# A change to a kernel

A Trainium2 kernel in raw Bass. Each change is traced through the code before it is run; then its result is given, and at the end why.

## The inputs

From the reference program:

~~~python
kernel_name = 'mk_gps_d1_gnn_r32_85af66'
~~~

The reference program's inputs, by name, type and shape:

~~~text
x: float32 [3125, 256]
src: int32 [50000]
dst: int32 [50000]
L0_gnn_W1: float32 [256, 128]
L0_gnn_b1: float32 [128]
L0_gnn_W2: float32 [128, 256]
L0_gnn_b2: float32 [256]
L0_mix_t: float32 [4]
L0_mix_w_qkv: float32 [256, 384]
L0_mix_mem_kv: float32 [2, 4, 32, 4]
L0_mix_w_out: float32 [128, 256]
L0_mix_b_out: float32 [256]
L0_mix_g_out: float32 [256]
L0_mix_g_pre: float32 [256]
L0_ffn_router_w: float32 [8, 256]
L0_ffn_w1: float32 [8, 256, 256]
L0_ffn_b1: float32 [8, 256]
L0_ffn_w2: float32 [8, 256, 256]
L0_ffn_b2: float32 [8, 256]
~~~

## The kernel

This version passes the check below. Parts that the changes do not touch are left out, as marked.

~~~python
from contextlib import ExitStack
import concourse.bass as bass
from concourse import mybir
ALU = mybir.AluOpType
ACT = mybir.ActivationFunctionType
AX = mybir.AxisListType
F32 = mybir.dt.float32
BF16 = mybir.dt.bfloat16
F16 = mybir.dt.float16
F32R = mybir.dt.float32r
I32 = mybir.dt.int32
P = 128
NODES, DIM, HID, EDGES = 3125, 256, 128, 50000
HEADS, HEAD_DIM, MEM = 4, 32, 4
EXPERTS = 8
W = 5
PT = 125
# ... lines 18 to 24 left out
CH = STEPS // P
KEYS = SLOTS * W
# ... lines 27 to 32 left out
BUFFERS = 2
SPILLED = CH - BUFFERS
FIRST_ORDER = [*range(CH - 1, -1, -1)]
SECOND_ORDER = [1, 0, *range(BUFFERS, CH)]
# ... lines 37 to 69 left out
        self.eng, self.sem, self.n, self.base = eng, sem, 0, 0
# ... lines 71 to 80 left out
def gps_layer(nc, x, src, dst, gnn_w1, gnn_b1, gnn_w2, gnn_b2, w_qkv, mem_kv, w_out, b_out, g_out,
              g_pre, router_w, moe_w1, moe_b1, moe_w2, moe_b2, out):
    ctx = ExitStack()
    with ctx:
        def sb(name, shape, dt, scope=ctx):
            return scope.enter_context(nc.sbuf_tensor(name, shape, dt))
        def sem(name):
            return ctx.enter_context(nc.semaphore(name))
        psA, psB, psC, psD = (ctx.enter_context(nc.psum_tensor(f"ps{n}", [P, 1024], F32)) for n in "ABCD")
# ... lines 90 to 98 left out
        with ExitStack() as st:
            places = sb("places", [P, STEPS // PAIR, 2, PAIR], BF16, st)
            brow, key = places[:, :, 0, :], places[:, :, 1, :]
        with ExitStack() as st:
# ... lines 103 to 109 left out
            ctxT = sb("ctxT", [P, P], F32, st)
        sb("places_area", [P, PLACES_BYTES], mybir.dt.uint8)
        ones_row = sb("ones_row", [1, P], F32)
        hs_max = sb("hs_max", [P, C + 1], F32)
        top_hs = sb("top_hs", [1, 8], F32)
        b1_max = sb("b1_max", [P, 1], F32)
        scale = sb("scale", [P, 2, 2], F32)
        b1_all = sb("b1_all", [P, HID], F32)
        w2g = sb("w2g", [P, DIM], F32)
        stats = sb("stats", [P, SLOTS, 6], F32)
        mv = sb("mv", [P, SLOTS, 2], F32)
        rstd = sb("rstd", [P, SLOTS], F32)
        acc_scale = sb("acc_scale", [P, 2, SLOTS], F32)
        small = sb("small", [P, 4, SLOTS], F32)
        mnorm = sb("mnorm", [P, SLOTS], F32)
        xnorm = sb("xnorm", [P, SLOTS], F32)
        wr = sb("wr", [P, 2, EXPERTS], F32)
        eb1 = sb("eb1", [P, 2 * EXPERTS], F32)
        zeros = sb("zeros", [P, ZERO_RUN], F32)
        mem_v = sb("mem_v", [P, MEM], F32)
        mem_k = sb("mem_k", [P, MEM], F32)
        kmax_col = sb("kmax_col", [P, 2], F32)
        zinv = sb("zinv", [P, 1], F32)
        until_experts = ExitStack()
        hs = sb("hs", [P, SLOTS, HID], F32, until_experts)
        sel = sb("sel", [P, CH, WINDOWS], F16, until_experts)
        PARTS_BYTES = 2 * CH * W * HID * 2
        BOTH_BYTES = 2 * 2 * HID * 4
        SUMS_BYTES = PARTS_BYTES + W * HID * 4 + W * P * 4 + BOTH_BYTES
        COUNTS_BYTES = KEYS * P * 2
        HOT_BYTES = 2 * UNIT * 2 * P * 2
        HS2_BYTES = SLOTS * 2 * HID * 2
        COUNTS_AT = SUMS_BYTES + HS2_BYTES + HOT_BYTES
        with ExitStack() as st:
            used = 0
            def early(name, shape, dt):
                nonlocal used
                size = {F32: 4, I32: 4, F16: 2, BF16: 2}[dt]
                for n in shape[1:]:
                    size *= n
                used += size
                return sb(name, shape, dt, st)
            def up_to(offset, name):
                nonlocal used
                assert used <= offset, (name, used, offset)
                if used < offset:
                    sb(f"before_{name}", [P, (offset - used) // 2], F16, st)
                used = offset
# ... lines 158 to 182 left out
            q_key = early("q_key", [P, TCH, P], F16)
            outside = early("outside", [P, STEPS], BF16)
            r_in = early("r_in", [P, STEPS], BF16)
            iota_s = early("iota_s", [P, STEPS], F16)
            tile_at = early("tile_at", [P, TCH, STEPS], F16)
            up_to(COUNTS_AT, "counts")
            e_dst = early("e_dst", [P, TCH, P], I32)
            e_src = early("e_src", [P, TCH, P], I32)
            dst_w = early("dst_w", [P, TCH, P], I32)
            src_w = early("src_w", [P, TCH, P], I32)
            src_c = early("src_c", [P, TCH, P], I32)
            src_d = early("src_d", [P, TCH, P], F32)
            dist = early("dist", [P, TCH, STEPS], F16)
            r_hot = early("r_hot", [P, W, STEPS], BF16)
            up_to(COUNTS_AT + COUNTS_BYTES, "second_counts")
            xn = early("xn", [P, SLOTS, DIM], F32)
            up_to(COUNTS_AT + 2 * COUNTS_BYTES, "qkv")
            qkv = early("qkv", [P, SLOTS, QKV + 1], F32)
            mix = qkv[:, :, HID:QKV]
        with ExitStack() as st:
            part2 = sb("part2", [P, 2, CH, W * HID], F16, st)
# ... lines 204 to 210 stand in the diff
                qT = sb("qT", [P, 2, 4 * PT], F32, late)
# ... lines 212 to 217 stand in the diff
        until_experts.close()
        slots = nc.dram_tensor("expert_slots", [EXPERTS * REGION + SLOT, ROW], F32).ap()
        expert_out = nc.dram_tensor("expert_out", [2 * NODES, DIM], F32).ap()
        kept = nc.dram_tensor("kept_counts", [SPILLED, P, P * KEYS], F16).ap()
        HS_SEL_BYTES = SLOTS * HID * 4 + CH * WINDOWS * 2 + 16
        with ExitStack() as st:
            w1_now = sb("w1_now", [P, 2, 2, 2, DIM], F32R, st)
            xs = sb("xs", [P, X_BUFS, 2, ROW], F32, st)
            sb("before_xT_hi", [P, HS_SEL_BYTES - 2 * 4 * DIM * 4 - X_BUFS * 2 * ROW * 4], mybir.dt.uint8, st)
            xT_hi = sb("xT_hi", [P, 2, 2, SLOT], F32R, st)
            g_sb = sb("g_sb", [P, 2, 2, SLOT], F32, st)
            h_hi = sb("h_hi", [P, 2, 2, SLOT], F32R, st)
            h_lo = sb("h_lo", [P, 2, 2, SLOT], F32R, st)
            y_first = sb("y_first", [P, 3, 2, DIM], F32, st)
            sb("before_b2", [P, SUMS_BYTES - 4 * 4 * SLOT * 4 - 3 * 2 * DIM * 4], mybir.dt.uint8, st)
            b2_rows = sb("b2_rows", [P, EXPERTS, DIM], F32, st)
            xT_lo = sb("xT_lo", [P, 2, 2, SLOT], F32R, st)
            sb("before_w", [P, HS2_BYTES - EXPERTS * DIM * 4 - 4 * SLOT * 4], mybir.dt.uint8, st)
            with ExitStack() as raw:
                w_raw = sb("w_raw", [P, 2, 2, EXPERTS, 2, DIM], F32, raw)
            with ExitStack() as last:
# ... lines 239 to 247 left out
            before = sb("before", [P, P], BF16, st)
# ... lines 249 to 382 left out
        in_b2 = sem("in_b2")
        b2_added = sem("b2_added")
        w1_now_ok = sem("w1_now_ok")
        gate_row_ok = sem("gate_row_ok")
        gate_ok = sem("gate_ok")
        upped = sem("upped")
        down = sem("down")
        y_ok = sem("y_ok")
        returned = [sem(f"returned{b}") for b in range(Y_BUFS)]
        back_in = [sem(f"back_in{c}") for c in range(C)]
        out_ready = sem("out_ready")
        acc_tok_ok = sem("acc_tok_ok")
        first_back_ok = sem("first_back_ok")
        merged = sem("merged")
        merge_used = sem("merge_used")
        hs_ok = sem("hs_ok")
        hs_high_ok = sem("hs_high_ok")
        hs_low_ok = sem("hs_low_ok")
        max_ok = sem("max_ok")
        max_in = sem("max_in")
        pow_ok = sem("pow_ok")
# ... lines 404 to 414 stand in the diff
        DOWN_WIDE = 8
        def logits_of(c):
            return (psD if c == C - 1 else psC)[0:PT, 768:768 + W * EXPERTS]
        def ranks_of(c):
            return (psD if c == C - 1 else psC)[0:PT, 832:832 + W * EXPERTS]
        def total_of(s):
            return (psD if s == STAGES - 1 else psC)[0:1, 896:896 + EXPERTS]
        def y_of(t):
            return (y_first, y_second)[t % Y_BUFS // 3][:, t % 3]
        def down_out(t, q):
            at = 512 * q if t < DOWN_WIDE else 512 * (t % 2)
            return (psC if t < DOWN_WIDE or q == 0 else psD)[:, at:at + DIM]
        NODE_ORDER = (4, 0, 1, 2, 3)
        def w2_out(c, d):
            if c == C - 1:
                return psD[0:PT, DIM * d:DIM * d + DIM] if d < 4 else psC[0:PT, 0:DIM]
            return psA[0:PT, DIM * d:DIM * d + DIM] if d < 4 else psD[0:PT, 640:640 + DIM]
        def mix_bank(pair):
            return (psA[:, 0:512], psA[:, 512:1024], psD[:, 0:512])[pair % 3]
        x_v = x.rearrange("(c p m) f -> p c (m f)", p=PT, m=W)
        acc_v = acc[:, :, :].rearrange("p (c m) f -> p c (m f)", m=W)
# ... lines 436 to 444 left out
        def _(sp):
# ... lines 446 to 459 left out
            for g, (c0, c1) in enumerate(X_GROUPS):
                for lo, hi in ((0, 112), (112, PT)):
                    sp.dma_start(acc_v[lo:hi, c0:c1], x_v[lo:hi, c0:c1]).then_inc(in_x[g], 16)
            loads = [
# ... lines 464 to 467 left out
                (w2g[:, :], gnn_w2),
# ... lines 469 to 476 left out
            for to, frm in loads:
                sp.dma_start(to, frm).then_inc(in_w, 16)
            assert len(loads) == 12
            sp.wait_ge(zeros_ok, 1)
            for g in range(len(X_GROUPS)):
                sp.wait_ge(in_x[g], 32)
            def clear(piece):
                at, size = ZERO_PIECES[piece]
                sp.dma_start(slots[at:at + size, :].rearrange("(p s) f -> p (s f)", p=P).rearrange("p (a b) -> p a b", b=ZERO_RUN),
                             zeros[:, :].unsqueeze(1).to_broadcast([P, size * ROW // P // ZERO_RUN, ZERO_RUN])).then_inc(zeroed, 16)
            for piece in range(len(ZERO_PIECES) - SPILLED):
                clear(piece)
            for k in range(SPILLED):
                sp.wait_ge(counts_ok, UNITS * (k + 1))
                sp.dma_start(kept[k], counts[:, k % BUFFERS].rearrange("p s j -> p (s j)")).then_inc(kept_ok[k], 16)
                clear(len(ZERO_PIECES) - SPILLED + k)
            sp.wait_ge(built, 2 * UNITS * CH)
            sp.dma_start(wout[:, :], w_out).then_inc(in_late, 16)
            sp.dma_start(bout_all[:, :], b_out.rearrange("(a f) -> a f", a=1).to_broadcast([P, DIM])).then_inc(in_late, 16)
            for i in range(BUFFERS, CH):
                k = FIRST_ORDER.index(SECOND_ORDER[i])
# ... lines 498 to 504 stand in the diff
            for half in range(2):
                part = slice(EXPERTS // 2 * half, EXPERTS // 2 * half + EXPERTS // 2)
                sp.dma_start(w2_raw[:, part].rearrange("p e k f -> p (e k) f"), moe_w2[part].rearrange("e (k p) f -> p (e k) f", p=P)).then_inc(in_w2[half], 16)
            for n in range(MOE_TILES):
                if n in STAGE_AT:
                    s = STAGE_AT.index(n)
                    sp.wait_ge(table_ok, 2 * s + 2)
                    sp.wait_ge(spread[s], 16 * 2 * W * (STAGE_BLOCKS[s] if s == 0 else 1))
                if n == 2:
                    sp.wait_ge(merged, 2 * C)
                at = sp.value_load(tab_r[0:1, n:n + 1], min_val=0, max_val=EXPERTS * REGION)
                if n >= X_BUFS:
                    sp.wait_ge(slots_transposed, n - X_BUFS + 1)
                    sp.wait_ge(gate_ok, n - X_BUFS + 1)
                    sp.wait_ge(gate_row_ok, n - X_BUFS + 1)
                sp.dma_start(xs[:, n % X_BUFS], slots[bass.ds(at, SLOT), :].rearrange("(p q) f -> p q f", q=2)).then_inc(slots_in[n % X_BUFS], 16)
                if n == 2:
                    sp.dma_start(b2_rows[:, :, :].rearrange("p e f -> p (e f)"),
                                 moe_b2.rearrange("(a e) f -> a (e f)", a=1).to_broadcast([P, EXPERTS * DIM])).then_inc(in_b2, 16)
            for b in range(Y_BUFS):
                sp.wait_ge(returned[b], 32 * ((MOE_TILES - b + Y_BUFS - 1) // Y_BUFS))
# ... lines 526 to 579 left out
        def _(v):
# ... lines 581 to 591 left out
            v.scalar_tensor_tensor(t_sum[:], t_lo[:], -1.0, t_last[:], ALU.mult, ALU.subtract).then_inc(range_ok, 1)
            st.did(v.tensor_tensor(t_len[:], t_last[:], t_lo[:], ALU.subtract))
# ... lines 594 to 627 left out
            v.tensor_copy(brow, psD[:].rearrange("p (g s) -> p g s", s=PAIR)).then_inc(q_used, 1)
# ... lines 629 to 636 left out
            for n in range(SLOTS):
                v.tensor_scalar(xn[0:PT, n, :], acc[0:PT, n, :], mv[0:PT, n, 0:1], rstd[0:PT, n:n + 1],
                                ALU.subtract, ALU.mult).then_inc(xn_ok, 1)
# ... lines 640 to 654 left out
            st.did(v.tensor_tensor(w_of_s[:], s_of[:], psA[:, 0:CH], ALU.subtract))
# ... lines 656 to 667 left out
            def hot_unit(slot, unit):
                pairs = UNIT // PAIR
                column = P * FIRST_ORDER[unit // UNITS] + UNIT * (unit % UNITS)
# ... lines 671 to 680 left out
            def query_start(part):
# ... lines 682 to 684 left out
                v.tensor_tensor(q, q, rb, ALU.subtract).then_inc(q_sub, 1)
# ... lines 686 to 736 left out
            def make_scales():
# ... lines 738 to 755 left out
                st.did(v.tensor_scalar(bits[:, 6:8], bits[:, 2:4], float((14 - 7) << 23), None, ALU.subtract))
# ... lines 757 to 764 left out
            def hs_low(layer, c, n):
                v.wait_ge(hs_high_ok, n + 1)
                now = slice(W * c, W * c + W)
                v.scalar_tensor_tensor(hs2[0:PT, now, 1, :], hs[0:PT, now, :], scale[0:PT, 0, layer:layer + 1],
                                       hs2[0:PT, now, 0, :], ALU.mult, ALU.subtract).then_inc(hs_low_ok, 1)
# ... lines 770 to 784 left out
            def key_start():
                keys = qkv[0:PT, :, HID:2 * HID]
                v.wait_ge(kmax_spread, 1)
                v.tensor_tensor(keys, keys, psC[0:PT, 640:640 + HID].unsqueeze(1).to_broadcast([PT, SLOTS, HID]), ALU.subtract).then_inc(k_sub, 1)
                v.tensor_tensor(memkT[:], memkT[:], psC[0:MEM, 640:640 + HID], ALU.subtract).then_inc(k_sub, 1)
# ... lines 790 to 802 left out
            def wmix_take():
                v.wait_ge(wmix_in, 1)
                v.tensor_copy(wmix[:], psD[:, 0:DIM]).then_inc(wmix_ok, 1)
# ... lines 806 to 817 left out
            def sums_low(chunk, nth, g):
                v.wait_ge(sums_high_ok, SG * nth + g + 1)
                v.scalar_tensor_tensor(sum_part(1, chunk, g), sum_place(nth, g), 1.0 / P, sum_part(0, chunk, g),
                                       ALU.mult, ALU.subtract).then_inc(sums_low_ok, 1)
            def new_hs(n):
# ... lines 823 to 828 left out
                v.scalar_tensor_tensor(post_v, (psD, psA)[n % 2][0:PT, 0:W * HID].rearrange("p (d f) -> p d f", d=W), scale[0:PT, 1, 0:1],
# ... lines 830 to 837 left out
            for i in range(CH - 1):
                k = FIRST_ORDER[i]
                for r in range(UNITS):
# ... lines 841 to 844 left out
                    if r in due:
# ... lines 846 to 848 left out
                        elif i:
                            sums_low(FIRST_ORDER[i - 1], i - 1, SG - 1)
# ... lines 851 to 853 left out
            sums_low(FIRST_ORDER[CH - 2], CH - 2, SG - 1)
# ... lines 855 to 858 left out
            sums_low(FIRST_ORDER[CH - 1], CH - 1, 0)
            new_hs(2)
            new_hs(3)
            for g in range(1, SG):
                sums_add(CH - 1, g)
                sums_low(FIRST_ORDER[CH - 1], CH - 1, g)
# ... lines 865 to 871 left out
            def router(c):
# ... lines 873 to 880 left out
                v.tensor_tensor(gap[0:PT], top[0:PT, :, 1], top[0:PT, :, 0], ALU.subtract).then_inc(logit_ok, 1)
# ... lines 882 to 884 left out
                                           topi[0:PT, :, j:j + 1].to_broadcast([PT, W, EXPERTS]), ALU.is_equal))
                st.wait()
                v.tensor_tensor(member[0:PT], pick[0:PT, 0], pick[0:PT, 1], ALU.add).then_inc(member_ok, 1)
                v.wait_ge(prob_tanh, c + 1)
                for j in range(2):
                    st.did(v.tensor_scalar(share[0:PT, j], half_gap[0:PT], 0.5 - j, 0.5, ALU.mult, ALU.add))
                st.wait()
                st.did(v.tensor_tensor(picked[0:PT], pick[0:PT], share[0:PT].unsqueeze(3).to_broadcast([PT, 2, W, EXPERTS]), ALU.mult))
                v.scalar_tensor_tensor(rows[0:PT, c, :, DIM + EXPERTS:ROW], pick[0:PT, 1], float(NODES),
                                       row_of[0:PT, W * c:W * c + W].unsqueeze(2).to_broadcast([PT, W, EXPERTS]), ALU.mult, ALU.add).then_inc(weights_in_row, 1)
                st.wait()
                v.tensor_tensor(rows[0:PT, c, :, DIM:DIM + EXPERTS], picked[0:PT, 0], picked[0:PT, 1], ALU.add).then_inc(weights_in_row, 1)
            def slot_places(c):
                v.wait_ge(rank_in, c + 1)
                st.did(v.tensor_tensor(place_of[0:PT], ranks_of(c).rearrange("p (n e) -> p n e", e=EXPERTS),
                                       region_at[0:PT].unsqueeze(1).to_broadcast([PT, W, EXPERTS]), ALU.add))
                st.did(v.tensor_reduce(members[0:PT], member[0:PT].rearrange("p n e -> p e n"), AX.X, ALU.add))
                st.wait()
                v.tensor_tensor(passed[0:PT], passed[0:PT], members[0:PT], ALU.add).then_inc(members_ok, 1)
                st.did(v.tensor_tensor(picked[0:PT], pick[0:PT], place_of[0:PT].unsqueeze(1).to_broadcast([PT, 2, W, EXPERTS]), ALU.mult))
                st.wait()
# ... lines 906 to 911 stand in the diff
                    v.wait_ge(acc_mixed, SLOTS)
                else:
                    v.wait_ge(tok_ok, W * c)
                v.wait_ge(second_in, c + 2)
                for d in NODE_ORDER:
                    v.scalar_tensor_tensor(a[:, d, :], w2_out(c, d), second_scale[0:PT, W * c + d:W * c + d + 1], a[:, d, :],
                                           ALU.mult, ALU.add).then_inc(second_ok, 1)
            def second_stats(c):
                a = acc[0:PT, W * c:W * c + W, :]
                v.wait_ge(second_ok, W * (c + 1))
                for d in range(W):
                    st.did(v.bn_stats(stats[0:PT, d, :], a[:, d, :]))
                st.wait()
                for d in range(W):
                    st.did(v.bn_aggr(mv[0:PT, d, :], stats[0:PT, d, :]))
                st.wait()
                v.tensor_scalar(small[0:PT, 2, 0:W], mv[0:PT, 0:W, 1], 1e-5, None, ALU.add).then_inc(var_ok, 1)
            def token_scale(c):
                v.wait_ge(std_ok, c + 3)
                st.did(v.reciprocal(rstd[0:PT, 0:W], small[0:PT, 3, 0:W]))
                st.wait()
# ... lines 933 to 937 left out
            def sums_done(i, g):
                sums_add(CH + i, g)
                sums_low(SECOND_ORDER[i], CH + i, g)
# ... lines 941 to 969 left out
            take_mix(4)
            add_mix(3)
            sums_done(2, 2)
            take_mix(5)
            add_mix(4)
            take_mix(6)
            add_mix(5)
            sums_done(3, 0)
            add_mix(6)
            sums_done(3, 1)
            sums_done(3, 2)
            for g in range(SG):
                sums_done(4, g)
            v.wait_ge(acc_mixed, SLOTS)
            v.wait_ge(consts, CONSTS + 1)
            st.did(v.tensor_scalar(before[:], ident_row[:], ident_col[:], None, ALU.is_gt))
            st.did(v.tensor_scalar(all_ones[:], ident_row[:], 0.0, 1.0, ALU.mult, ALU.add))
            st.did(v.tensor_scalar(region_at[:], ident_row[:, 0:EXPERTS], float(REGION), None, ALU.mult))
            st.did(v.memset(passed[:], 0.0))
            st.did(v.tensor_tensor(upto[:], ident_row[0:1, 0:EXPERTS].unsqueeze(1).to_broadcast([1, EXPERTS, EXPERTS]),
                                   ident_row[0:1, 0:EXPERTS].unsqueeze(2).to_broadcast([1, EXPERTS, EXPERTS]), ALU.is_le))
# ... lines 991 to 998 stand in the diff
            sums_second(5, 0)
            token_scale(0)
            sums_done(5, 1)
            add_tokens(0)
            sums_done(5, 2)
            def total_read(s):
                v.wait_ge(total_in, s + 1)
                v.tensor_scalar(tiles_f[:], total_of(s), 1.0 / SLOT, 0.498 if s == STAGES - 1 else -0.498, ALU.mult, ALU.add).then_inc(total_used, 1)
            def table(s):
                quota = STAGE_AT[s + 1] - STAGE_AT[s]
                now = slice(STAGE_AT[s], STAGE_AT[s + 1])
                pe_, pn_, te_, tn_, ta_ = past_e[:, 0:quota], past_n[:, 0:quota], tile_e[:, 0:quota], tile_n[:, 0:quota], tile_at_r[:, 0:quota]
                v.wait_ge(total_used, s + 1)
                st.did(v.tensor_copy(tiles_i[:], tiles_f[:]))
                st.wait()
                st.did(v.tensor_copy(tiles_n[:], tiles_i[:]))
                st.wait()
                st.did(v.tensor_tensor(tiles_new[:], tiles_n[:], given[:, 0:EXPERTS], ALU.subtract))
                st.did(v.tensor_tensor(tiles_step[:], given[:, 1:EXPERTS + 1], tiles_n[:], ALU.subtract))
                st.wait()
                st.did(v.tensor_tensor(tiles_sq[:], upto[:], tiles_new[:, :].unsqueeze(1).to_broadcast([1, EXPERTS, EXPERTS]), ALU.mult))
# ... lines 1020 to 1024 left out
                st.did(v.tensor_tensor(taken[:], tiles_new[:], tiles_end[:], ALU.subtract))
                st.wait()
                st.did(v.tensor_reduce(te_, pe_, AX.X, ALU.add))
                st.did(v.tensor_tensor(pn_, pe_, tiles_step[:, :].unsqueeze(1).to_broadcast([1, quota, EXPERTS]), ALU.mult))
                st.did(v.tensor_scalar(taken[:], taken[:], float(quota), 0.0, ALU.add, ALU.max))
                st.wait()
                v.tensor_scalar(tab_e[:, now], te_, EXPERTS - 1.0, None, ALU.min).then_inc(table_ok, 1)
                st.did(v.tensor_reduce(tn_, pn_, AX.X, ALU.add))
                st.did(v.tensor_tensor(taken[:], taken[:], tiles_new[:], ALU.min))
                st.wait()
                st.did(v.scalar_tensor_tensor(tn_, ident_row[0:1, 0:quota], given[:, 0:1], tn_, ALU.add, ALU.add))
                st.did(v.tensor_scalar(ta_, te_, float(REGION), None, ALU.mult))
                st.wait()
                st.did(v.scalar_tensor_tensor(ta_, tn_, float(SLOT), ta_, ALU.mult, ALU.add))
                st.did(v.tensor_tensor(given[:, 0:EXPERTS], given[:, 0:EXPERTS], taken[:], ALU.add))
                st.wait()
                v.tensor_scalar(tab_r[:, now], ta_, float(EXPERTS * REGION), None, ALU.min).then_inc(table_ok, 1)
            def w1_low(half):
                part = slice(EXPERTS // 2 * half, EXPERTS // 2 * half + EXPERTS // 2)
                v.wait_ge(w_hi_ok, half + 1)
                v.tensor_tensor(w1_split[:, 0, part], w1_raw[:, part], w1_split[:, 1, part].bitcast(F32), ALU.subtract).then_inc(w_lo_ok, 1)
            def w2_low(half):
                part = slice(EXPERTS // 2 * half, EXPERTS // 2 * half + EXPERTS // 2)
# ... lines 1048 to 1059 stand in the diff
            second_stats(2)
            sums_add(CH + 6, 1)
            token_scale(2)
            sums_second(6, 1)
# ... lines 1064 to 1069 stand in the diff
            sums_add(CH + 7, 0)
            second_stats(3)
            sums_second(7, 0)
            token_scale(3)
            total_read(0)
            table(0)
# ... lines 1076 to 1081 stand in the diff
            second_adds(4)
            for t in range(-2, MOE_TILES):
                if t + 2 < MOE_TILES:
                    n = t + 2
                    v.wait_ge(slots_high_ok, n + 1)
                    if n >= 2:
                        v.wait_ge(upped, 2 * n - 2)
                    v.tensor_tensor(xT_lo[:, n % 2], psA[:, 512 * (n % 2):512 * (n % 2) + 512].rearrange("p (k s) -> p k s", k=2),
                                    xT_hi[:, n % 2].bitcast(F32), ALU.subtract).then_inc(slots_low_ok, 1)
                if t == -2:
                    second_stats(4)
                    token_scale(4)
                if t == -1:
                    w2_low(1)
                if t >= 0:
                    stage = stage_of(t)
                    if t in STAGE_AT:
                        v.wait_ge(table_ok, 2 * stage + 2)
                    e = v.value_load(tab_e[0:1, t:t + 1], min_val=0, max_val=EXPERTS - 1)
                    if t >= Y_BUFS:
                        v.wait_ge(returned[t % Y_BUFS], 32 * (t // Y_BUFS))
# ... lines 1103 to 1105 left out
                if 0 <= t + 1 < MOE_TILES:
                    n = t + 1
                    v.wait_ge(hidden_high_ok, n + 1)
                    v.tensor_tensor(h_lo[:, n % 2], g_sb[:, n % 2], h_hi[:, n % 2].bitcast(F32), ALU.subtract).then_inc(hidden_low_ok, 1)
# ... lines 1110 to 1141 left out
        def _(pe):
            pe.wait_ge(q_ready, 1)
            for q, ps in ((q_wt, psA), (q_r, psB), (q_key, psC), (q_b, psD)):
# ... lines 1145 to 1203 left out
            for n in range(SLOTS):
# ... lines 1205 to 1209 left out
                if n >= FIRST:
                    for j in range(2):
                        g = 2 * (n - FIRST) + j
                        build(g, j, (n - FIRST) % 2, (psA, psD)[(n - FIRST) % 2])
# ... lines 1214 to 1240 left out
            def mix_weights():
# ... lines 1242 to 1244 left out
                pe.matmul(psD[:, 0:DIM], ctxT[:], wout[:], start=True, stop=True).then_inc(wmix_in, 1)
            def q_transposes(g):
# ... lines 1247 to 1253 left out
                for t in range(tiles):
                    m = pe.transpose((psC, psD)[g % 2][:, 512 + PT * t:512 + PT * t + PT], qkv[0:PT, n0 + t, 0:HID], ident[0:PT, 0:PT])
# ... lines 1256 to 1268 left out
            SUM_LIST = [(g, a, d) for g, ds in enumerate(SUM_GROUPS) for a in range(SLOTS) for d in ds]
            BY_BLOCK = [(g, W * c + m, d) for c in BLOCK_ORDER for g, ds in enumerate(SUM_GROUPS) for m in range(W) for d in ds]
# ... lines 1271 to 1283 left out
            def merge(n):
                c, ps = BLOCK_ORDER[n], (psD, psA)[n % 2]
                pe.wait_ge(merge_used, max(n, 1))
                pe.wait_ge(sums_low_ok, SG * (FIRST_ORDER.index(chunks_of(c)[0]) + 1))
# ... lines 1288 to 1296 left out
            for k in range(CH - 1):
                due = 0
                for j in range(2 * UNITS):
                    g = 2 * UNITS * (k + 1) + j
                    if k == 0 and j == 4:
                        spread_scales()
                    build(g, j, j // 2 % 2, (psA, psD)[j // 2 % 2])
                    alone = FIRST_ALONE if k == 0 else 0
                    if j == alone:
                        pe.wait_ge(counts_ok, UNITS * (k + 1))
                    while (2 * UNITS - alone) * due < (len(SUM_LIST) - 6) * (j + 1 - alone):
                        add_sum(k % BUFFERS, SUM_LIST, due, k)
                        due += 1
                for i in range(due, len(SUM_LIST)):
                    add_sum(k % BUFFERS, SUM_LIST, i, k)
            pe.wait_ge(counts_ok, UNITS * CH)
            merge(0)
            merge(1)
            for i in range(2 * SLOTS):
                add_sum((CH - 1) % BUFFERS, SUM_LIST, i, CH - 1)
            merge(2)
            merge(3)
            for i in range(2 * SLOTS, len(SUM_LIST)):
                add_sum((CH - 1) % BUFFERS, SUM_LIST, i, CH - 1)
            key_tops()
            merge(4)
# ... lines 1323 to 1335 stand in the diff
                        pe.wait_ge(second_ok, W * (c - 1) + 1)
                    for part in range(2):
                        pe.matmul(o, hs2[0:PT, W * c + d, part, :], diag[0:PT, 0:PT], start=part == 0, stop=False)
                    for k in chunks_of(c):
                        for part in range(2):
                            m = pe.matmul(o, part2[:, part, k, HID * d:HID * d + HID], sel[:, k, PT * c:PT * c + PT],
# ... lines 1342 to 1353 stand in the diff
                    pe.wait_ge(tok_ok, W * (c + 1))
                    if c:
                        pe.wait_ge(token_full_ok, 3 * c)
                        pe.wait_ge(members_ok, c)
                    if c == C - 2:
                        pe.wait_ge(total_used, 1)
                for j in js:
                    if c == C - 1:
                        o = psD[:, P * (j % 8):P * (j % 8) + PT]
                    else:
                        o = psA[:, P * j:P * j + PT] if j < 8 else psC[:, 512 + P * (j - 8):512 + P * (j - 8) + PT]
                    m = pe.transpose(o, rows[0:PT, c, j % W, P * (j // W):P * (j // W) + P], ident[0:PT, 0:PT])
                m.then_inc(tok_transposed, 1)
            THREE = ((0, 0), (0, 1), (1, 0))
            def logits(c):
                pe.wait_ge(token_full_ok, 3 * c + 3)
                if c:
                    pe.wait_ge(members_ok, c)
                for d in range(W):
                    for k in range(2):
                        m = pe.matmul(logits_of(c)[:, EXPERTS * d:EXPERTS * d + EXPERTS], tokT[:, k, PT * d:PT * d + PT], wr[:, k, :], start=(k == 0), stop=(k == 1))
# ... lines 1375 to 1389 left out
                    pe.wait_ge(total_used, s)
                pe.matmul(total_of(s), all_ones[0:PT, 0:1], passed[0:PT, :], start=True, stop=True).then_inc(total_in, 1)
            Q = SLOTS
            second_sums(0, 0, 5 * Q)
            context()
            second_sums(1, 0, Q)
            context_turn()
            second_sums(1, Q, 2 * Q)
            mix_weights()
            second_sums(1, 2 * Q, 4 * Q)
            q_transposes(0)
            second_sums(1, 4 * Q, 5 * Q)
            for s in range(5):
                q_transposes(s + 1)
                attend(s)
                second_sums(2, s * Q, s * Q + Q)
            q_transposes(6)
            attend(5)
            second_sums(3, 0, Q)
            attend(6)
            second_sums(3, Q, 5 * Q)
# ... lines 1411 to 1427 stand in the diff
            second_sums(6, 52, 66)
            logits(1)
            times_w2(2)
            second_sums(6, 66, 76)
            ranks(1)
            second_sums(6, 76, 5 * Q)
            second_sums(7, 0, 30)
            token_transposes(2, range(2 * W))
            second_sums(7, 30, 44)
            logits(2)
            merge_transposed(3)
            ranks(2)
            second_sums(7, 44, 54)
            times_w2(3)
            totals(0)
            second_sums(7, 54, 114)
            token_transposes(3, range(2 * W))
            second_sums(7, 114, 5 * Q)
            logits(3)
            merge_transposed(4)
            ranks(3)
# ... lines 1449 to 1452 left out
            for t in range(-2, MOE_TILES):
# ... lines 1454 to 1467 left out
                if 0 <= t + 1 < MOE_TILES:
# ... lines 1469 to 1471 left out
                    for h in range(2):
# ... lines 1473 to 1475 left out
                        for i, (a, b) in enumerate(THREE):
# ... lines 1477 to 1487 left out
                if t >= 0:
# ... lines 1489 to 1502 left out
                    for q in range(2):
                        o = down_out(t, q)
                        for i, (a, b) in enumerate(THREE):
# ... lines 1506 to 1512 left out
        def _(act):
# ... lines 1514 to 1522 left out
            def xn_copy(n):
# ... lines 1524 to 1526 left out
                act.copy(xnT[:, n % 2, :, :], psB[:, 512 * (n % 2):512 * (n % 2) + 256].rearrange("p (k q) -> p k q", k=2)[:, :, 0:PT]).then_inc(xn_transposed_ok, 1)
# ... lines 1528 to 1537 left out
            def take_counts(unit):
                k, u = unit // UNITS, unit % UNITS
                if u == 0 and k >= BUFFERS:
                    act.wait_ge(summed, SG * (k - BUFFERS + 1))
                    act.wait_ge(kept_ok[k - BUFFERS], 16)
                act.wait_ge(built, 2 * unit + 2)
                act.copy(counts[:, k % BUFFERS, UNIT * u:UNIT * u + UNIT, :].rearrange("p (h s) j -> p h (s j)", h=2),
                         (psA, psD)[unit % 2][:, :].rearrange("p (h x) -> p h x", h=2)[:, :, 0:GROUP * KEYS]).then_inc(counts_ok, 1)
            xn_copy(0)
            for n in range(SLOTS):
# ... lines 1548 to 1550 left out
                act.copy(hs[0:PT, n, :], psC[0:PT, 512 * (n % 2):512 * (n % 2) + HID]).then_inc(projected_h_ok, 1)
# ... lines 1552 to 1567 left out
            def q_copy(g):
# ... lines 1569 to 1572 left out
                act.copy(qT[:, g % 2, 0:PT * tiles], (psC, psD)[g % 2][:, 512:512 + PT * tiles]).then_inc(q_transposed_ok, 1)
# ... lines 1574 to 1580 left out
            def sums_high(chunk, nth, g):
                if SG * nth + g >= 2:
                    act.wait_ge(sums_low_ok, SG * nth + g - 1)
                act.wait_ge(summed, SG * nth + g + 1)
                act.copy(sum_place(nth, g).rearrange("p (d f) -> p d f", f=HID), sum_parts(g)[:, :, 1, :]).then_inc(sums_out, 1)
                act.wait_ge(sums_added, SG * nth + g + 1)
                act.activation(sum_part(0, chunk, g), sum_place(nth, g), ACT.Copy, scale=1.0 / P).then_inc(sums_high_ok, 1)
            due = {UNITS // 2 - 1: 0, UNITS - 3: 1}
            for i, k in enumerate(FIRST_ORDER):
                for r in range(UNITS if i < CH - 1 else 0):
                    if i or r >= 2:
                        take_counts(UNITS * (i + 1) + r)
                    if r in due:
                        sums_high(k, i, due[r])
                for g in range(SG - 1 if i < CH - 1 else 0, SG):
                    sums_high(k, i, g)
            for n, c in enumerate(BLOCK_ORDER):
                act.wait_ge(hs_ok, C + n + 2)
                hs_high(1, c)
            act.wait_ge(merged, C)
            def second_high(i, g):
                sums_high(SECOND_ORDER[i], CH + i, g)
            def agg_copy(c):
                act.wait_ge(merged, C + c + 1)
# ... lines 1605 to 1612 stand in the diff
            def token_copies(c, parts=TOKEN_PARTS):
                if c:
                    act.wait_ge(logit_in, c)
                for k, d0, d1, ps in parts:
                    if (k, d0) == (0, 0):
                        act.wait_ge(tok_transposed, c + 1)
                    act.copy(tokT[:, k, PT * d0:PT * d1].rearrange("p (d q) -> p d q", q=PT),
                             ps.rearrange("p (d q) -> p d q", q=P)[:, :, 0:PT]).then_inc(token_full_ok, 1)
            def tokens(c):
                a = acc[0:PT, W * c:W * c + W, :]
                act.wait_ge(token_scale_ok, c + 1)
                for d in range(W):
                    act.activation(rows[0:PT, c, d, 0:DIM], a[:, d, :], ACT.Identity, bias=shift[0:PT, d:d + 1],
                                   scale=rstd[0:PT, d:d + 1]).then_inc(tok_ok, 1)
            def gap_tanh(c):
                act.wait_ge(logit_ok, c + 1)
                act.activation(half_gap[0:PT], gap[0:PT], ACT.Tanh, scale=-0.5).then_inc(prob_tanh, 1)
            act.preload_act_table(ACT.Exp)
            q_exponential(0)
            k_exponential()
            q_exponential(1)
            act.preload_act_table(ACT.Sqrt)
            for g in range(SG):
                second_high(0, g)
            second_high(1, 0)
            second_high(1, 1)
            q_copy(0)
            second_high(1, 2)
            q_copy(1)
            squares(0)
            q_copy(2)
            squares(1)
            second_high(2, 0)
            q_copy(3)
            squares(2)
            q_copy(4)
            squares(3)
            second_high(2, 1)
            q_copy(5)
            squares(4)
            second_high(2, 2)
            q_copy(6)
# ... lines 1655 to 1662 stand in the diff
                act.copy(w1_split[:, 1, part], w1_raw[:, part]).then_inc(w_hi_ok, 1)
            def w2_high(half):
                part = slice(EXPERTS // 2 * half, EXPERTS // 2 * half + EXPERTS // 2)
                act.wait_ge(in_w2[half], 16)
                act.copy(w2_hi[:, part], w2_raw[:, part]).then_inc(w_hi_ok, 1)
            act.preload_act_table(ACT.Sqrt)
            agg_copy(0)
            second_high(5, 0)
            std(0)
            tokens(0)
            second_high(5, 1)
            token_copies(0)
            second_high(5, 2)
            act.preload_act_table(ACT.Tanh)
            gap_tanh(0)
            agg_copy(1)
            act.preload_act_table(ACT.Sqrt)
            agg_copy(2)
            std(1)
            tokens(1)
            second_high(6, 0)
# ... lines 1684 to 1687 left out
            second_high(6, 1)
            std(2)
            tokens(2)
            second_high(6, 2)
# ... lines 1692 to 1698 left out
            second_high(7, 0)
            std(3)
            tokens(3)
            second_high(7, 1)
            token_copies(3)
            second_high(7, 2)
# ... lines 1705 to 1711 left out
            for t in range(-2, MOE_TILES):
                if t + 2 < MOE_TILES:
# ... lines 1714 to 1717 left out
                    act.copy(xT_hi[:, n % 2], psA[:, 512 * (n % 2):512 * (n % 2) + 512].rearrange("p (k s) -> p k s", k=2)).then_inc(slots_high_ok, 1)
# ... lines 1719 to 1723 left out
                    act.copy(w1_now[:, n % 2], w1_split[:, :, bass.ds(e, 1), :, :].rearrange("p s a k f -> p s (a k) f")).then_inc(w1_now_ok, 1)
                    sa.did(act.copy(bias_now[:, n % 2, :], eb1[:, bass.ds(2 * e, 2)]))
# ... lines 1726 to 1729 left out
                if 0 <= t + 1 < MOE_TILES:
# ... lines 1731 to 1739 left out
                    act.copy(h_hi[:, n % 2], g_sb[:, n % 2]).then_inc(hidden_high_ok, 1)
# ... lines 1741 to 1752 left out
def kernel(**inputs):
# ... lines 1754 to 1763 left out
    for i, (shape, dtype) in enumerate(_OUTS):
# ... lines 1765 to 1770 left out
~~~

## The check

Each version is built for the chip and then run in the instruction-level simulator with its race detector on. The run must end, and the outputs must be finite and agree with the reference within bounds. A version can fail by a data race, a semaphore race, a deadlock, NaN or inf, wrong values, a read of memory that it has not written, or a refusal by the build. The simulator fills memory that was never written with NaN and refuses most reads of bytes that still belong to an earlier tile.

## Change 1, to the kernel above

~~~diff
--- before.py
+++ after.py
@@ -204,7 +204,7 @@
             with ExitStack() as late:
                 square = sb("square", [P, 4, DIM], BF16, late)
             post = sb("post", [P, W * HID], F32, st)
-            aggT = sb("aggT", [P, W, P], F32, st)
+            aggT_hi = sb("aggT_hi", [P, W, P], F32R, st)
             sum_both = sb("sum_both", [P, 2, 2 * HID], F32, st)
             hs2 = sb("hs2", [P, SLOTS, 2, HID], F16, st)
             with ExitStack() as late:
@@ -212,6 +212,9 @@
                 wmix = sb("wmix", [P, DIM], F32, late)
                 wout = sb("wout", [P, DIM], F32, late)
                 bout_all = sb("bout_all", [P, DIM], F32, late)
+            with ExitStack() as late:
+                w2g_split = sb("w2g_split", [P, 2, DIM], F32R, late)
+                aggT_lo = sb("aggT_lo", [P, W, P], F32R, late)
             hot = sb("hot", [P, 2, UNIT // PAIR, 2, P, PAIR], BF16, st)
             counts = sb("counts", [P, BUFFERS, P, KEYS], F16, st)
             counts5 = counts[:, :, :, :].rearrange("p r s (a d) -> p r a d s", d=W)
@@ -404,11 +407,11 @@
         pow_in = sem("pow_in")
         scale_ok = sem("scale_ok")
         second_sums_ok = sem("second_sums_ok")
+        second_sums_low_ok = sem("second_sums_low_ok")
         second_in = sem("second_in")
         second_ok = sem("second_ok")
         stored = sem("stored")
         kept_ok = [sem(f"kept_ok{k}") for k in range(SPILLED)]
-        back_ok = [sem(f"back_ok{k}") for k in range(SPILLED)]
         block = ctx.enter_context(nc.Block())
         TOKEN_PARTS = ((0, 0, W, psA[:, 0:W * P]), (1, 0, 3, psA[:, W * P:8 * P]), (1, 3, W, psC[:, 512:512 + 2 * P]))
         LAST_TOKEN_PARTS = ((0, 0, W, psD[:, 0:W * P]), (1, 0, 3, psD[:, W * P:8 * P]), (1, 3, W, psD[:, 0:2 * P]))
@@ -498,7 +501,7 @@
                 sp.wait_ge(kept_ok[k], 16)
                 sp.wait_ge(summed, SG * (CH + i - BUFFERS + 1))
                 sp.dma_start(counts[:, i % BUFFERS].rearrange("p s j -> p (s j)"),
-                             kept[k]).then_inc(back_ok[k], 16)
+                             kept[k]).then_inc(kept_ok[k], 16)
             sp.wait_ge(summed, SG * (2 * CH - 1))
             sp.dma_start(w1_raw.rearrange("p e k f -> p (e k) f"), moe_w1.rearrange("e (k p) f -> p (e k) f", p=P)).then_inc(in_w1, 16)
             sp.wait_ge(summed, SG * 2 * CH)
@@ -906,6 +909,12 @@
                 st.did(v.tensor_reduce(place_f[0:PT], picked[0:PT], AX.X, ALU.add))
                 st.wait()
                 v.tensor_copy(place[0:PT, :, W * c:W * c + W], place_f[0:PT]).then_inc(place_ok, 1)
+            def agg_low(c):
+                v.wait_ge(second_sums_ok, 2 * c + 3)
+                v.tensor_tensor(aggT_lo[:, 0:4, 0:PT], psD[:, 0:4 * PT].rearrange("p (d q) -> p d q", d=4),
+                                aggT_hi[:, 0:4, 0:PT].bitcast(F32), ALU.subtract).then_inc(second_sums_low_ok, 1)
+                v.tensor_tensor(aggT_lo[:, 4, 0:PT], psD[:, 512:512 + PT], aggT_hi[:, 4, 0:PT].bitcast(F32),
+                                ALU.subtract).then_inc(second_sums_low_ok, 1)
             def second_adds(c):
                 a = acc[0:PT, W * c:W * c + W, :]
                 if c == 0:
@@ -991,8 +1000,11 @@
             st.wait()
             st.did(v.memset(given[:], 0.0))
             st.wait()
+            v.wait_ge(second_sums_ok, 1)
+            v.tensor_tensor(w2g_split[:, 1, :], w2g[:, :], w2g_split[:, 0, :].bitcast(F32), ALU.subtract).then_inc(second_sums_low_ok, 1)
             def sums_second(i, g):
                 sums_low(SECOND_ORDER[i], CH + i, g)
+            agg_low(0)
             second_adds(0)
             sums_add(CH + 5, 0)
             second_stats(0)
@@ -1048,12 +1060,14 @@
                 v.wait_ge(w_hi_ok, 2 + half + 1)
                 v.tensor_tensor(w2_lo[:, part], w2_raw[:, part], w2_hi[:, part].bitcast(F32), ALU.subtract).then_inc(w_lo_ok, 1)
             router(0)
+            agg_low(1)
             slot_places(0)
             second_adds(1)
             second_stats(1)
             token_scale(1)
             sums_done(6, 0)
             add_tokens(1)
+            agg_low(2)
             router(1)
             second_adds(2)
             slot_places(1)
@@ -1064,6 +1078,7 @@
             sums_done(6, 2)
             add_tokens(2)
             router(2)
+            agg_low(3)
             slot_places(2)
             w1_low(0)
             second_adds(3)
@@ -1076,6 +1091,7 @@
             sums_done(7, 1)
             sums_done(7, 2)
             router(3)
+            agg_low(4)
             w1_low(1)
             slot_places(3)
             w2_low(0)
@@ -1323,13 +1339,13 @@
             key_top_spread()
             def second_sums(i, lo, hi):
                 if i >= BUFFERS and lo == 0:
-                    pe.wait_ge(back_ok[FIRST_ORDER.index(SECOND_ORDER[i])], 16)
+                    pe.wait_ge(kept_ok[FIRST_ORDER.index(SECOND_ORDER[i])], 32)
                 for n in range(lo, hi):
                     add_sum(i % BUFFERS, SUM_LIST if i else BY_BLOCK, n, CH + i)
             def merge_transposed(c):
                 pe.wait_ge(sums_low_ok, SG * (CH + SECOND_ORDER.index(chunks_of(c)[-1]) + 1))
                 if c:
-                    pe.wait_ge(second_sums_ok, 2 * c)
+                    pe.wait_ge(second_sums_low_ok, 2 * c + 1)
                 for d in range(W):
                     o = psD[:, PT * d:PT * d + PT] if d < 4 else psD[:, 512:512 + PT]
                     if d == 4 and c:
@@ -1342,12 +1358,13 @@
                                           start=False, stop=(k == chunks_of(c)[-1] and part == 1))
                 m.then_inc(merged, 1)
             def times_w2(c):
-                pe.wait_ge(second_sums_ok, 2 * c + 2)
+                pe.wait_ge(second_sums_low_ok, 2 * c + 3)
                 if c:
                     pe.wait_ge(second_ok, W * c)
                     pe.wait_ge(token_full_ok, 3 * c)
                 for d in NODE_ORDER:
-                    m = pe.matmul(w2_out(c, d), aggT[:, d, 0:PT], w2g[:], start=True, stop=True)
+                    for i, (a, b) in enumerate(THREE):
+                        m = pe.matmul(w2_out(c, d), (aggT_hi, aggT_lo)[a][:, d, 0:PT], w2g_split[:, b, :], start=(i == 0), stop=(i == 2))
                 m.then_inc(second_in, 1)
             def token_transposes(c, js):
                 if js[0] == 0:
@@ -1411,17 +1428,17 @@
             second_sums(4, 0, 5 * Q)
             second_sums(5, 0, 20)
             merge_transposed(0)
-            second_sums(5, 20, 36)
+            second_sums(5, 20, 44)
             times_w2(0)
-            second_sums(5, 36, 112)
+            second_sums(5, 44, 112)
             token_transposes(0, range(2 * W))
             second_sums(5, 112, 5 * Q)
             logits(0)
             merge_transposed(1)
             ranks(0)
-            second_sums(6, 0, 14)
+            second_sums(6, 0, 18)
             times_w2(1)
-            second_sums(6, 14, 20)
+            second_sums(6, 18, 20)
             merge_transposed(2)
             second_sums(6, 20, 52)
             token_transposes(1, range(2 * W))
@@ -1605,8 +1622,8 @@
                 act.wait_ge(second_in, c + 1)
                 if c == 0:
                     act.wait_ge(acc_mixed, SLOTS)
-                act.copy(aggT[:, 0:4, 0:PT], psD[:, 0:4 * PT].rearrange("p (d q) -> p d q", d=4)).then_inc(second_sums_ok, 1)
-                act.copy(aggT[:, 4, 0:PT], psD[:, 512:512 + PT]).then_inc(second_sums_ok, 1)
+                act.copy(aggT_hi[:, 0:4, 0:PT], psD[:, 0:4 * PT].rearrange("p (d q) -> p d q", d=4)).then_inc(second_sums_ok, 1)
+                act.copy(aggT_hi[:, 4, 0:PT], psD[:, 512:512 + PT]).then_inc(second_sums_ok, 1)
             def std(c):
                 act.wait_ge(var_ok, c + 2)
                 act.activation(small[0:PT, 3, 0:W], small[0:PT, 2, 0:W], ACT.Sqrt).then_inc(std_ok, 1)
@@ -1655,8 +1672,11 @@
             squares(5)
             second_high(3, 0)
             squares(6)
-            for i, g in [(3, 1), (3, 2), (4, 0), (4, 1), (4, 2)]:
+            for i, g in [(3, 1), (3, 2), (4, 0)]:
                 second_high(i, g)
+            act.copy(w2g_split[:, 0, :], w2g[:, :]).then_inc(second_sums_ok, 1)
+            for g in (1, 2):
+                second_high(4, g)
             def w1_high(half):
                 part = slice(EXPERTS // 2 * half, EXPERTS // 2 * half + EXPERTS // 2)
                 act.wait_ge(in_w1, 16)
~~~

### Trace

Step 1. Hunks in order.
- `aggT` (F32) becomes `aggT_hi` (F32R), with the same bytes.
- A new `late` scope after `bout_all` holds `w2g_split` [P,2,DIM] and `aggT_lo` [P,W,P], both F32R.
- `second_sums_low_ok` is added and the `back_ok` list is removed.
- The reload DMA increments `kept_ok[k]`.
- `agg_low(c)` is added on Vector. It reads psD and `aggT_hi` and writes `aggT_lo`.
- Vector writes `w2g_split[:, 1]`. `agg_low(0..4)` are inserted among the router, slot and add calls.
- PE: the reload wait becomes `kept_ok` 32. `merge_transposed` waits for low 2c+1 and `times_w2` for low 2c+3, and the product becomes three matmuls over `THREE`.
- The splits of `second_sums` move (36 to 44, 14 to 18).
- ACT: `agg_copy` writes `aggT_hi`, and a new copy writes `w2g_split[:, 0]` after `second_high(4, 0)`.

Step 2. `kept_ok`. Can one increment meet the other's wait? SP stores kept[k] (+16), then runs `sp.wait_ge(kept_ok[k], 16)` before it issues the reload (+16). The two DMAs are never in flight together, so the value 32 means that the reload landed. ACT's wait for 16 in `take_counts` is met by the store alone. The last removed `back_ok` wait is replaced by the 32 wait. Nothing is lost here.

Step 3. Counts of `second_sums_ok`. ACT's w2g copy gives 1, and `agg_copy(0)` gives 2 and 3. `agg_low(0)` waits for 3. For c=2 the value is 7 and the wait is 2·2+3=7. For c=4 it is 11 and 11. Low counts: w2g gives 1, and `agg_low(c)` ends at 2c+3. `merge_transposed(1)` waits for 3, so both halves of block 0 have been read from psD. `times_w2(4)` waits for 11. All agree.

Step 4. PSUM. Does Vector read psD while ACT reads the same bank? `agg_low(c)` starts only after both copies of `agg_copy(c)`. PE overwrites psD only after the low counts. The new reads have one PSUM input and one SBUF input each, which VectorE permits. `w2_out` for c<4 with d=4 is psD column 640, and PE writes it after low 2c+3. No conflict is visible.

Step 5. Cycles. Does `agg_low(2)` before `router(1)` block anything? It needs `merge_transposed(2)` on PE, which stands before `token_transposes(1)` and needs `second_ok` ≥ 6. `second_adds(1)` has already run, giving 10. ACT's `agg_copy(2)` follows `agg_copy(1)` and waits for `second_in` 3, which `times_w2(1)` supplies given the extra earlier increment that `second_adds` also counts on (c+2). `agg_low(1)` follows `router(0)`, which supplies the tanh that ACT handles before `agg_copy(1)`. `agg_low(3)` needs `merge_transposed(3)` after `logits(2)`, fed by `router(1)` and sums already issued. No cycle is found.

Step 6. `THREE` is defined after `def times_w2` but before its first call, so the name resolves. F32R operands are paired with F32R, and the producers write F32R.

Step 7. Where do the new tensors lie? The earlier `late` scope closes after `bout_all`, so `w2g_split` starts at the end of `hs2`, where `qT` and `hot` also start. Call that offset 0. `w2g_split` takes 2·256·4 = 2048 bytes (0..2048), and `aggT_lo` takes 5·128·4 = 2560 (2048..4608).

Step 8. Against the older tenants. `qT` covers 0..4000 and `wmix` 4000..5024. ACT's write to `w2g_split[:, 0]` follows `second_high(4, 0)`, whose `summed` wait is met by PE sums issued after `attend(6)`. MATMULs complete in program order, so `qT` is dead. `aggT_lo` is written after `merge_transposed(0)`, later still. `hot` was last read when `built` reached its end. These overlays close.

Step 9. Against the later tenants. Expert-phase layout from the start of `hs`: `before_xT_hi` pads to `HS_SEL_BYTES`, `before_b2` pads `SUMS_BYTES` and `before_w` pads `HS2_BYTES`. Then `w_raw` begins, which is offset 0 again. It is 2·2·8·2·256·4 = 65536 bytes, four blocks of 16384. So `w_raw` covers both new tensors.

Step 10. Which block is `w1_raw`? The lines that name it are left out, but bounds are printed. SP loads it after `summed` ≥ `SG * (2 * CH - 1)`, when `second_sums(7)` may be reading counts buffer 1. With two PSUM banks holding UNIT·125 counts, UNIT is 8, so hot is 8192 bytes and buffer 1 starts at 8192+32000 = 40192. A 16384-byte `w1_raw` must therefore lie in block 0 or 1. ACT copies `w1_raw` to `w1_split[:, 1]` and Vector then subtracts that from `w1_raw` into `w1_split[:, 0]`. Raw in the hi block would be destroyed by the first copy, so raw shares the low block, block 0: 0..16384. A `w1_split` starting one block later would put [:, 1, 0:4] at 32768..40960, reaching into buffer 1, so it starts at 0.

Step 11. Timing. SP issues the `moe_w1` DMA once `second_sums(6)` is finished (`summed` 45). After that PE still runs `times_w2(2)` at the earliest mid-pass 6 (already done), then `times_w2(3)` inside pass 7 and `times_w2(4)` later. Each reads `w2g_split` (0..2048) and `aggT_lo` (2048..4608). SP's printed waits before the DMA name only `kept_ok` and `summed`, and neither covers these reads.

Step 12. Does anything order `agg_low(3)` or `times_w2(3)` with that DMA? Vector's order is `router(2)`, `agg_low(3)`, `slot_places(2)`, `w1_low(0)`. The wait tied to `in_w1` sits in ACT's `w1_high`, and Vector meets it only in `w1_low(0)`, after `agg_low(3)`. `times_w2(3)` waits for low 9, `second_ok` 15 and `token_full_ok` 9, all of which come without `in_w1`. So the DMA write into 0..16384 and the PE reads of 0..4608, and Vector's write of 2048..4608, have no order between them.

Step 13. Aftermath. `w1_low(0)` writes `w1_split[:, 0, 0:4]`, bytes 0..8192, before `times_w2(4)`, so the last block would multiply by expert weights. `agg_low(4)` then puts aggregates over the low part of expert 1. These are wrong values as well, but they come after the unordered accesses.

Step 14. Weighing. Semaphore counts, PSUM banks and queue order hold. The fault is lifetime: `w2g_split` and `aggT_lo` stay live to block 4 in bytes that SP refills during block 3. The race detector should meet the unordered DMA write against `aggT_lo`/`w2g_split` first, with wrong values behind it. The remaining doubt is the unseen naming of `w1_raw`. Forecast: a data race.

Verdict before the run: it fails with a data race (chance of passing: 7 in 100).

### Result

The version read memory that it had not written, or went out of bounds.

~~~text
RuntimeError: Attempt to read data for sbuf tensor w2g_split (id: 100) accessed memory that's potentially conflicting with
  - w_raw (line 86, 
~~~

## Trying a fix

Steps 9 and 11 found this. The cut message names `w2g_split` as read while its bytes conflict with `w_raw`, the tensor that step 9 lays over it. Both new tensors need places that survive `times_w2(4)`: `w2g_split` under `post`, `aggT_lo` under `hs`.

~~~diff
--- before.py
+++ after.py
@@ -131,4 +131,7 @@
         kmax_col = sb("kmax_col", [P, 2], F32)
         zinv = sb("zinv", [P, 1], F32)
+        with ExitStack() as late:
+            sb("before_aggT_lo", [P, 4 * DIM * 4], mybir.dt.uint8, late)
+            aggT_lo = sb("aggT_lo", [P, W, P], F32R, late)
         until_experts = ExitStack()
         hs = sb("hs", [P, SLOTS, HID], F32, until_experts)
@@ -204,4 +207,6 @@
             with ExitStack() as late:
                 square = sb("square", [P, 4, DIM], BF16, late)
+            with ExitStack() as late:
+                w2g_split = sb("w2g_split", [P, 2, DIM], F32R, late)
             post = sb("post", [P, W * HID], F32, st)
             aggT_hi = sb("aggT_hi", [P, W, P], F32R, st)
@@ -213,7 +218,4 @@
                 wout = sb("wout", [P, DIM], F32, late)
                 bout_all = sb("bout_all", [P, DIM], F32, late)
-            with ExitStack() as late:
-                w2g_split = sb("w2g_split", [P, 2, DIM], F32R, late)
-                aggT_lo = sb("aggT_lo", [P, W, P], F32R, late)
             hot = sb("hot", [P, 2, UNIT // PAIR, 2, P, PAIR], BF16, st)
             counts = sb("counts", [P, BUFFERS, P, KEYS], F16, st)
~~~

`w2g_split` fills 2048 of `post`'s 2560 bytes; their next tenant is `y_first`, written after `second_adds(4)`. `aggT_lo` takes bytes 4096 to 6656 of `hs`, below `xs` at 8192; the next tenant is the second half of `w1_now`. No space is added. The risks are a left-out late use of `post` or `hs`, and `w1_now` being written before PE finishes `times_w2(4)`; both look unlikely. Chance of passing: 82 in 100.

The patched version passed the check.

The run confirms that bytes under `post` and `hs` serve these tensors up to `times_w2(4)` in the simulator; the patched version was not run on a chip. The patch cures the fault and gives up no part of the change. No run tested the two moves separately. That nothing left out uses `post` or `hs` late, and that `w1_now` is written after `times_w2(4)`, rests on left-out lines.

## Why change 1 failed

The rule that decides, from the stated check, is that most reads of bytes another tensor has taken are refused. Before the change `aggT` stood before `hs2` and `w2g` in its own bytes, both clear of `w_raw`. By the code's order and the inferred place of `w1_split`, a chip would multiply by expert weights (not run).

The trace in hindsight. Steps 7, 9, 10 and 11 reached the cause; step 14 ranked it wrongly: "The race detector should meet the unordered DMA write". Step 12 said the waits of `times_w2(3)` "come without `in_w1`", yet its low count needs `agg_copy(3)`, and the place of that call relative to `w1_high(0)` on ACT was assumed. The printed lines settle the later read, as step 13 half saw: `w1_low(0)` stands before `second_adds(3)`, so the load is ordered before `times_w2(4)`. Given the placement of step 10, that is an ordered read of another tensor's bytes, and the stated check refuses it before values are compared. The printed part of the message does not name the instruction whose read was refused. Step 13 called it only wrong values. It also placed `agg_low(4)` over expert 1; bytes 2048..4608 cover expert 1 and 512 bytes of expert 2. Step 11 wrote that SP's printed waits before the DMA "name only `kept_ok` and `summed`"; they also name `in_x`, `zeros_ok`, `counts_ok` and `built`, and none of these covers the reads either. Step 10's place for `w1_raw` remains an inference: the message names `w_raw`, not a block of it, and the patched version moves both tensors clear of all four blocks.

To carry over. When a new tensor is placed in a reused region, compare its last use, read or write, with the first write of every later tenant of those bytes, and its own first write with the last use of every earlier tenant. If the waits order a later tenant's write before a read of the new tensor, with no write of the new tensor to those bytes in between, forecast for most reads a refused read of another tensor's data rather than a race.
